# A change to a kernel

A Trainium2 kernel in Tile for eight cores. Each change is traced through the code before it is run; then its result is given, and at the end why.

## The inputs

From the reference program:

~~~python
kernel_name = 'mk_vit_tower_d1_tok_img768_r4_74b2d3'
~~~

The reference program's inputs, by name, type and shape, before any split over the cores:

~~~text
x: bfloat16 [128, 3, 128, 128]
L0_tok_conv_w: bfloat16 [196, 3, 3, 3]
L0_tok_conv_b: bfloat16 [196]
L0_tok_score_w: bfloat16 [3]
L0_tok_embed_w: bfloat16 [3, 192]
L0_tok_embed_b: bfloat16 [192]
L0_attn_Wq: bfloat16 [192, 256]
L0_attn_Wk: bfloat16 [192, 256]
L0_attn_Wv: bfloat16 [192, 256]
L0_attn_Wo: bfloat16 [256, 192]
L0_attn_Wg: bfloat16 [192, 192]
L0_ffn_router_w: bfloat16 [8, 192]
L0_ffn_router_b: bfloat16 [8]
L0_ffn_expert_w: bfloat16 [8, 192, 192]
L0_ffn_expert_b: bfloat16 [8, 192]
~~~

## The kernel

This version passes the check below.

~~~python
import ml_dtypes
import numpy as np
import concourse.bass as bass
import concourse.tile as tile
from concourse import mybir
F32 = mybir.dt.float32
BF = mybir.dt.bfloat16
F16 = mybir.dt.float16
ALU = mybir.AluOpType
AF = mybir.ActivationFunctionType
AX = mybir.AxisListType
PSUM = bass.MemoryType.PSUM
DRAM = bass.MemoryType.DRAM
NI = 16
S = 196
D = 192
HI = 34
LO = 6
TT = 98
W = 130
PL = W * W
NPX = 16384.0
CR = 1.5 * 2.0 ** 23
U16 = mybir.dt.uint16
QS = 2.0 ** 16
CB = 1.5 * 2.0 ** 24
CDD = 2.0 ** 24
I32 = mybir.dt.int32
GRP = 2
SMAX = 60.0
TG = 14
def input_shard_spec():
    return {"x": (("core_a", "core_b", "hbm"), None, None, None)}
def kernel(tc, ins, outs):
    nc = tc.nc
    out = outs[0]
    V, A, G, PE, SP = nc.vector, nc.scalar, nc.gpsimd, nc.tensor, nc.sync
    from contextlib import ExitStack
    with ExitStack() as es:
        cp = es.enter_context(tc.tile_pool(name="const", bufs=1))
        sp = es.enter_context(tc.tile_pool(name="work", bufs=2))
        ep_ = es.enter_context(tc.tile_pool(name="evp", bufs=1))
        hp = es.enter_context(tc.tile_pool(name="hpool", bufs=3))
        rlp = es.enter_context(tc.tile_pool(name="rlp", bufs=5))
        sm = es.enter_context(tc.tile_pool(name="small", bufs=3))
        pl = es.enter_context(tc.tile_pool(name="plog", bufs=3, space=PSUM))
        pld = es.enter_context(tc.tile_pool(name="plogd", bufs=2, space=PSUM))
        pa = es.enter_context(tc.tile_pool(name="pacc", bufs=1, space=PSUM))
        pm = es.enter_context(tc.tile_pool(name="pmisc", bufs=2, space=PSUM))
        dp = es.enter_context(tc.tile_pool(name="dram", bufs=1, space=DRAM))
        def psm(shape, dt=F32, name="pm"):
            return pm.tile(shape, dt, name=name, tag="pm")
        ctab = np.zeros((128, 998), np.float32)
        ctab[:, 802:998] = np.arange(S)[None, :]
        ctab[:, 0:128] = np.eye(128)
        ctab[0:98, 128:226] = (np.arange(98)[:, None] <= np.arange(98)[None, :])
        ctab[:, 226:260] = (HI - 1 - np.arange(HI))[None, :]
        ctab[:, 260:266] = (LO - 1 - np.arange(LO))[None, :]
        r_ = np.arange(128) % 32
        ctab[:, 566:572] = (r_[:, None] % LO == np.arange(LO)[None, :]) & (r_ < 5 * LO)[:, None]
        ctab[:, 268] = (r_ >= 3 * LO) & (r_ < 4 * LO)
        ctab[:, 269] = (r_ >= 4 * LO) & (r_ < 5 * LO)
        for v in range(3):
            ctab[:, 572 + v] = (r_ >= v * LO) & (r_ < (v + 1) * LO)
        p_ = np.arange(128) % 64
        ctab[:, 576:704] = 1.0
        ctab[:, 270] = (p_ < 63)
        ctab[:, 271] = (p_ == 63)
        one_row = (p_ == 63)[:, None]
        ctab[:, 272:370] = np.where(one_row, -CB, 0.0)
        ctab[:, 370:468] = np.where(one_row, (97 - np.arange(98) - 48)[None, :] / 128.0, 0.0)
        ctab[:, 468:566] = np.where(one_row, CB, 0.0)
        ctab[:, 704:802] = np.where(one_row, CDD, 0.0)
        seltab = np.zeros((8, 8 * 97), np.float32)
        for e in range(8):
            seltab[e, e * 97:(e + 1) * 97] = 1.0
        ct_d = nc.inline_tensor(ctab, name="ctab_k")
        sl_d = nc.inline_tensor(seltab, name="seltab_k")
        ct = cp.tile([128, 998], F32, name="ct")
        SP.dma_start(ct[:], ct_d[:, :])
        cw = cp.tile([98, 2, 28], BF, name="cw")
        A.dma_start(cw[:, :, 0:27], ins["L0_tok_conv_w"].rearrange("(j p) c a b -> p j (c a b)", p=98))
        A.dma_start(cw[:, :, 27:28], ins["L0_tok_conv_b"].rearrange("(j p o) -> p j o", p=98, o=1))
        scw = cp.tile([128, 3], BF, name="scw")
        A.dma_start(scw[:], ins["L0_tok_score_w"].rearrange("(o c) -> o c", o=1).to_broadcast([128, 3]))
        xall = cp.tile([128, NI, 3, W], BF, name="xall")
        NIM = 2
        im = [cp.tile([128, 64 * W], BF, name=f"im{k}") for k in range(NIM)]
        xp = [dp.tile([3, PL], BF, name=f"xp{k}") for k in range(NI)]
        zrow = cp.tile([3, 2, W], BF, name="zrow")
        V.memset(zrow[:], 0.0)
        V.memset(xall[:, :, :, 0:1], 0.0)
        V.memset(xall[:, :, :, 129:130], 0.0)
        on_d = nc.inline_tensor(np.ones((5, 64 * W), ml_dtypes.bfloat16), name="ones_k")
        for k in range(NIM):
            for g in range(4):
                A.dma_start(im[k][32 * g + 27:32 * g + 32, :], on_d[:, :])
        def load_x(i0, i1):
            for c in range(3):
                SP.dma_start(xall[:, i0:i1, c, 1:129], ins["x"][i0:i1, c].rearrange("i y x -> y i x"))
        load_x(0, 1)
        load_x(1, 4)
        load_x(4, NI)
        def load_image(i):
            load_im(xp[i], xall[:, i], im[i % NIM])
        def load_im(xpad, xsrc, t):
            p3 = xpad[:].rearrange("c (y x) -> c y x", x=W)
            SP.dma_start(p3[:, 0:130:129, :], zrow[:])
            SP.dma_start(p3[:, 1:129, :].rearrange("c y x -> y c x"), xsrc)
            for hh in range(2):
                for k in range(2):
                    for c in range(3):
                        src = bass.AP(xpad[:].tensor, xpad[:].offset + c * PL + 64 * hh * W, [[W, 3], [1, 3], [1, 64 * W - 2]])
                        q0 = 64 * hh + 32 * k + 9 * c
                        SP.dma_start(t[q0:q0 + 9, 0:64 * W - 2], src)
        load_image(0)
        slf = cp.tile([8, 776], F32, name="slf")
        SP.dma_start(slf[:], sl_d[:, :])
        ident = cp.tile([128, 128], BF, name="ident")
        V.tensor_copy(ident[:], ct[:, 0:128])
        nbias = cp.tile([128, 1], F32, name="nbias")
        V.memset(nbias[:], 1.0 - CDD)
        T34 = cp.tile([128, 2, 5, 98], BF, name="T34")
        V.tensor_copy(T34[:], ct[:, 272:468].rearrange("p (a c) -> p a c", a=2).unsqueeze(2).to_broadcast([128, 2, 5, 98]))
        W4 = cp.tile([128, S], F32, name="W4")
        V.tensor_copy(W4[:, 0:98], ct[:, 468:566])
        V.tensor_copy(W4[:, 98:196], ct[:, 704:802])
        cps = psm([128, S], name="cps")
        for g in range(4):
            for j in range(2):
                PE.matmul(cps[32 * g:32 * g + 28, j * 98:(j + 1) * 98], cw[:, j, :], ident[0:98, 0:98], start=True, stop=True)
        for g in range(4):
            r0 = slice(32 * g, 32 * g + 28)
            if g % 2 == 0:
                V.tensor_copy(W4[r0, 0:98], cps[r0, 98:196])
                V.tensor_copy(W4[r0, 98:196], cps[r0, 0:98])
            else:
                V.tensor_scalar(out=W4[r0, 98:196], in0=cps[r0, 98:196], scalar1=-1.0, scalar2=None, op0=ALU.mult)
        wsb = sm.tile([98, 2, 2], F32, name="wsb")
        for j in range(2):
            V.tensor_reduce(out=wsb[:, j, 0:1], in_=cw[:, j, 0:27], axis=AX.X, op=ALU.add, apply_absolute_value=True)
            V.tensor_reduce(out=wsb[:, j, 1:2], in_=cw[:, j, 27:28], axis=AX.X, op=ALU.add, apply_absolute_value=True)
        wmx = sm.tile([98, 2], F32, name="wmx")
        V.tensor_tensor(out=wmx[:], in0=wsb[:, 0, :], in1=wsb[:, 1, :], op=ALU.max)
        bw = cp.tile([128, 2], F32, name="bw")
        for k in range(2):
            bps = psm([128, 98], name="bps")
            PE.matmul(bps[:], wmx[:, k:k + 1].to_broadcast([98, 128]), ct[0:98, 0:98], start=True, stop=True)
            V.tensor_reduce(out=bw[:, k:k + 1], in_=bps[:], axis=AX.X, op=ALU.max)
        wtab = [cp.tile([128, S], BF, name=f"wtab{k}") for k in range(2)]
        qsc = cp.tile([128, NI], F32, name="qsc")
        xmx = cp.tile([128, NI], F32, name="xmx")
        def bounds(i0, i1, mx=None):
            n = i1 - i0
            if mx is None:
                mx = sm.tile([128, NI], F32, name="mx")
                V.tensor_reduce(out=mx[:, 0:n], in_=xall[:, i0:i1].rearrange("p i c x -> p i (c x)"), axis=AX.X, op=ALU.max, apply_absolute_value=True)
            mT = psm([NI, 128], name="mT")
            PE.transpose(mT[0:n, :], mx[:, 0:n], ct[:, 0:128])
            gx = sm.tile([NI, 1], F32, name="gx")
            V.tensor_reduce(out=gx[0:n], in_=mT[0:n, :], axis=AX.X, op=ALU.max)
            gd = sm.tile([NI, NI], F32, name="gd")
            V.tensor_scalar(out=gd[0:n, 0:n], in0=ct[0:n, 0:n], scalar1=gx[0:n], scalar2=None, op0=ALU.mult)
            gp = psm([128, NI], name="gpb")
            PE.matmul(gp[:, 0:n], ct[0:n, 576:704], gd[0:n, 0:n], start=True, stop=True)
            V.tensor_copy(xmx[:, i0:i1], gp[:, 0:n])
            q = qsc[:, i0:i1]
            V.tensor_scalar(out=q, in0=xmx[:, i0:i1], scalar1=bw[:, 0:1], scalar2=bw[:, 1:2], op0=ALU.mult, op1=ALU.add)
            V.tensor_scalar(out=q, in0=q, scalar1=1e-30, scalar2=1e30, op0=ALU.max, op1=ALU.min)
            V.tensor_scalar(out=q.bitcast(I32), in0=q.bitcast(I32), scalar1=0x7F800000, scalar2=None, op0=ALU.bitwise_and)
            V.reciprocal(q, q)
            V.tensor_scalar(out=q, in0=q, scalar1=QS, scalar2=None, op0=ALU.mult)
            V.tensor_scalar(out=q, in0=q, scalar1=ct[:, 270:271], scalar2=ct[:, 271:272], op0=ALU.mult, op1=ALU.add)
        def scale_tables(i):
            G.tensor_scalar(out=wtab[i % 2][:], in0=W4[:], scalar1=qsc[:, i:i + 1], scalar2=0.0, op0=ALU.mult, op1=ALU.add)
        bounds(0, 1)
        scale_tables(0)
        idh = cp.tile([128, 128], F16, name="idh")
        V.tensor_copy(idh[:], ct[:, 0:128])
        dscore = cp.tile([128, 3, 128], BF, name="dscore")
        for c in range(3):
            V.tensor_tensor(out=dscore[:, c, :], in0=ident[:], in1=scw[:, c:c + 1].to_broadcast([128, 128]), op=ALU.mult)
        cmask = cp.tile([98, 98], BF, name="cmask")
        V.tensor_copy(cmask[:], ct[0:98, 128:226])
        sel = cp.tile([8, 8, 97], BF, name="sel")
        V.tensor_copy(sel[:], slf[:].rearrange("p (e m) -> p e m", e=8))
        mhalf = cp.tile([128, 2], F32, name="mhalf")
        V.memset(mhalf[:], -0.5)
        wq = cp.tile([96, 2, 256], BF, name="wq")
        wk = cp.tile([96, 2, 256], BF, name="wk")
        wv = cp.tile([96, 2, 256], BF, name="wv")
        wg = cp.tile([96, 2, 192], BF, name="wg")
        wo = cp.tile([128, 2, 192], BF, name="wo")
        A.dma_start(wq[:], ins["L0_attn_Wq"].rearrange("(k p) m -> p k m", p=96))
        A.dma_start(wk[:], ins["L0_attn_Wk"].rearrange("(k p) m -> p k m", p=96))
        A.dma_start(wv[:], ins["L0_attn_Wv"].rearrange("(k p) m -> p k m", p=96))
        A.dma_start(wg[:], ins["L0_attn_Wg"].rearrange("(k p) m -> p k m", p=96))
        A.dma_start(wo[:], ins["L0_attn_Wo"].rearrange("(k p) m -> p k m", p=128))
        rwn = cp.tile([8, 192], BF, name="rwn")
        A.dma_start(rwn[:], ins["L0_ffn_router_w"][:, :])
        wen = cp.tile([96, 16, 192], BF, name="wen")
        A.dma_start(wen[:], ins["L0_ffn_expert_w"].rearrange("e (k p) h -> p (e k) h", p=96))
        hiC = cp.tile([128, HI, 64], BF, name="hiC")
        loC = cp.tile([128, 64, LO], BF, name="loC")
        vlb = [cp.tile([128, 64, 32], BF, name=f"vl{k}") for k in range(2)]
        wo2 = cp.tile([128, 2, 192], BF, name="wo2")
        ebB = cp.tile([98, 192], BF, name="ebB")
        A.dma_start(ebB[:], ins["L0_tok_embed_b"].rearrange("(o d) -> o d", o=1).to_broadcast([98, 192]))
        feb = cp.tile([128, 3, 192], BF, name="feb")
        A.dma_start(feb[:].rearrange("p a d -> p (a d)"), ins["L0_tok_embed_w"].rearrange("(o c) d -> o (c d)", o=1).to_broadcast([128, 576]))
        femb = cp.tile([128, 194], F32, name="femb")
        wr = cp.tile([97, 2, 8], BF, name="wr")
        A.dma_start(wr[96:97, 0, :], ins["L0_ffn_router_b"].rearrange("(o e) -> o e", o=1))
        we = cp.tile([97, 2, 8, 192], BF, name="we")
        A.dma_start(we[96:97, 0, :, :], ins["L0_ffn_expert_b"].rearrange("(o e) d -> o e d", o=1))
        NP2 = 2
        vx = [cp.tile([98, 2, 4, 65], F16, name=f"vx{k}") for k in range(NP2)]
        xT2 = [cp.tile([97, 2, S], F16, name=f"xT2{k}") for k in range(NP2)]
        nsh = cp.tile([128, NI, 128], BF, name="nsh")
        cz = cp.tile([98, NI, 2], F32, name="cz")
        fl = cp.tile([128, 1], I32, name="fl")
        def prep_bound():
            G.memset(nsh[:], 0.0)
            G.memset(cz[:], 1.0)
            mx = sm.tile([128, NI], F32, name="mx")
            for a in range(1, NI, 3):
                V.tensor_reduce(out=mx[:, a:a + 3], in_=xall[:, a:a + 3].rearrange("p i c x -> p i (c x)"), axis=AX.X, op=ALU.max, apply_absolute_value=True)
                yield
            yield
            bounds(1, NI, mx[:, 1:NI])
            sab = sm.tile([128, 1], F32, name="sab")
            V.tensor_reduce(out=sab[:], in_=scw[:], axis=AX.X, op=ALU.add, apply_absolute_value=True)
            fb = sm.tile([128, 1], F32, name="fb")
            V.tensor_reduce(out=fb[:], in_=xmx[:], axis=AX.X, op=ALU.max)
            V.tensor_tensor(out=fb[:], in0=fb[:], in1=sab[:], op=ALU.mult)
            V.tensor_scalar(out=fl[:], in0=fb[:], scalar1=SMAX, scalar2=None, op0=ALU.is_gt)
            yield
        def prep_rest():
            for k in range(2):
                G.memset(vlb[k][:], 0.0)
            G.tensor_copy(hiC[:], ct[:, 226:260].unsqueeze(2).to_broadcast([128, HI, 64]))
            G.tensor_copy(loC[:], ct[:, 260:266].unsqueeze(1).to_broadcast([128, 64, LO]))
            for k in range(NP2):
                G.memset(vx[k][:], 1.0)
                G.memset(xT2[k][:], 1.0)
            G.tensor_scalar(out=wo2[:], in0=wo[:], scalar1=0.5, scalar2=None, op0=ALU.mult)
            yield
            for e in range(8):
                eps_ = yield from pt([96, 2, 192], BF, name="eps")
                for kc in range(2):
                    for dc in range(2):
                        PE.transpose(eps_[:, kc, dc * 96:(dc + 1) * 96], wen[:, e * 2 + dc, kc * 96:(kc + 1) * 96], ident[0:96, 0:96])
                yield
                A.copy(we[0:96, :, e, :], eps_[:])
                rel()
                yield
            rps = yield from pt([96, 2, 8], BF, name="rps")
            for kc in range(2):
                PE.transpose(rps[:, kc, :], rwn[:, kc * 96:(kc + 1) * 96], ident[0:8, 0:8])
            yield
            A.copy(wr[0:96], rps[:])
            rel()
            yield
            V.tensor_scalar(out=femb[:, 0:192], in0=feb[:, 0, :], scalar1=ct[:, 572:573], scalar2=None, op0=ALU.mult)
            for v in range(1, 3):
                V.scalar_tensor_tensor(out=femb[:, 0:192], in0=feb[:, v, :], scalar=ct[:, 572 + v:573 + v], in1=femb[:, 0:192], op0=ALU.mult, op1=ALU.add)
            V.tensor_copy(femb[:, 192:194], ct[:, 268:270])
        def ln_stats(h, pfx):
            st = sm.tile([98, 2, 6], F32, name=pfx + "st")
            mv = sm.tile([98, 2, 2], F32, name=pfx + "mv")
            for t in range(2):
                V.bn_stats(st[:, t, :], h[:, t, :])
                V.bn_aggr(mv[:, t, :], st[:, t, :])
            rs = sm.tile([98, 2], F32, name=pfx + "rs")
            ve = sm.tile([98, 2], F32, name=pfx + "ve")
            V.tensor_scalar(out=ve[:], in0=mv[:, :, 1], scalar1=1e-5, scalar2=None, op0=ALU.add)
            G.tensor_tensor(out=rs[:], in0=ve[:], in1=mhalf[0:98, :], op=ALU.pow)
            return mv, rs
        def ln_nb(mv, rs, pfx):
            nb = sm.tile([98, 2], F32, name=pfx + "nb")
            V.scalar_tensor_tensor(out=nb[:], in0=mv[:, :, 0], scalar=-1.0, in1=rs[:], op0=ALU.mult, op1=ALU.mult)
            return nb
        def ln_apply(h, xn, rs, nb):
            for t in range(2):
                G.tensor_scalar(out=xn[:, t, :], in0=h[:, t, :], scalar1=rs[:, t:t + 1], scalar2=nb[:, t:t + 1], op0=ALU.mult, op1=ALU.add)
        live = [0]
        def pt(shape, dt=F32, name="pm"):
            while live[0] >= 2:
                yield
            live[0] += 1
            return psm(shape, dt, name)
        def rel():
            live[0] -= 1
        st_a, st_b, mines = {}, {}, {}
        def stage_a(i, bufs=None):
            imt, wt_i, mw = bufs or (im[i % NIM], wtab[i % 2], sp.tile([128, 128], F32, name="mw"))
            st_a[i] = mw
            for n in range(13):
                y0, nt = 5 * n, min(5, 64 - 5 * n)
                pd = [pld.tile([128, 5, 98], F32, name="ld") for _ in range(2)]
                pb = [pl.tile([128, 5, 98], F32, name="lb") for _ in range(2)]
                rws = [slice(64 * hh, 64 * hh + 64) for hh in range(2)]
                for q in range(nt):
                    for hh in range(2):
                        y = y0 + q
                        PE.matmul(pd[hh][:, q, :], imt[rws[hh], y * W:y * W + 128], wt_i[rws[hh], 98:196], start=True, stop=True)
                for q in range(nt):
                    for hh in range(2):
                        y = y0 + q
                        PE.matmul(pb[hh][:, q, :], imt[rws[hh], y * W:y * W + 128], wt_i[rws[hh], 0:98], start=(q == 0), stop=False)
                for a in range(2):
                    for hh in range(2):
                        y = y0 + nt - 1
                        PE.matmul(pb[hh][:, 0:nt, :], imt[rws[hh], y * W:y * W + 128], T34[rws[hh], a, 0:nt, :], start=False, stop=(a == 1))
                for hh in range(2):
                    rl = rlp.tile([128, 5, 98], F32, name="rl")
                    A.activation(out=rl[:, 0:nt, :], in_=pd[hh][:, 0:nt, :], func=AF.Relu, bias=nbias[:])
                    for q in range(nt):
                        jk = rlp.tile([128, 98], BF, name="jk")
                        ti = 2 * (y0 + q) + hh
                        V.tensor_tensor_reduce(out=jk[:], in0=pb[hh][:, q, :], in1=rl[:, q, :], scale=1.0, scalar=-3.0e38,
                                               op0=ALU.add, op1=ALU.max, accum_out=mw[:, ti:ti + 1])
                        if q == 2 and hh == 0 and n % 2 == 1:
                            yield
                    yield
        def stage_b(i, hf):
            xt = xall[:, i]
            mw = st_a[i]
            if hf == 0:
                rg = yield from pt([128, 4, 128], name="rg")
                for c in range(3):
                    PE.matmul(rg[:, c, :], xt[:, c, 1:129], ident[:], start=True, stop=True)
                for c in range(3):
                    PE.matmul(rg[:, 3, :], xt[:, c, 1:129], dscore[:, c, :], start=(c == 0), stop=False)
                PE.matmul(rg[:, 3, :], ident[:], nsh[:, i, :], start=False, stop=True)
                yield
                vv = sp.tile([128, 4, 64, 2], BF, name="vv")
                ef = sp.tile([128, 64, 2], F32, name="ef")
                A.activation(out=ef[:], in_=rg[:, 3, :].rearrange("p (g r) -> p r g", g=2), func=AF.Exp)
                yield
                rgs = sp.tile([128, 3, 64, 2], BF, name="rgs")
                A.copy(rgs[:], rg[:, 0:3, :].rearrange("p c (g r) -> p c r g", g=2))
                rel()
                yield
                G.tensor_tensor(out=vv[:, 0:3, :, :], in0=rgs[:], in1=ef[:].unsqueeze(1).to_broadcast([128, 3, 64, 2]), op=ALU.mult)
                G.tensor_scalar(out=vv[:, 3, :, :], in0=ef[:], scalar1=1.0, scalar2=0.0, op0=ALU.mult, op1=ALU.add)
                acc = pa.tile([128, 4 * HI], F32, name="acc")
                st_b[i] = (vv, acc)
                yield
            vv, acc = st_b[i]
            mh = mw[:, 64 * hf:64 * hf + 64]
            t1 = sm.tile([128, 64], F32, name="t1")
            G.tensor_scalar(out=t1[:], in0=mh, scalar1=1.0, scalar2=CR, op0=ALU.mult, op1=ALU.add)
            kk = sm.tile([128, 64], F32, name="kk")
            G.tensor_scalar(out=kk[:], in0=t1[:], scalar1=1.0, scalar2=-CR, op0=ALU.mult, op1=ALU.add)
            wd = sm.tile([128, 64], F32, name="wd")
            G.tensor_tensor(out=wd[:], in0=mh, in1=kk[:], op=ALU.subtract)
            par = sm.tile([128, 64], U16, name="par")
            V.tensor_scalar(out=par[:], in0=t1[:].bitcast(U16).rearrange("p (t k) -> p t k", k=2)[:, :, 0], scalar1=1, scalar2=None, op0=ALU.bitwise_and)
            G.tensor_scalar(out=kk[:], in0=wd[:], scalar1=128.0 / LO, scalar2=(48.0 - 0.5 * (LO - 1)) / LO, op0=ALU.mult, op1=ALU.add)
            hi17 = sm.tile([128, 64], F32, name="hi17")
            G.tensor_scalar(out=hi17[:], in0=kk[:], scalar1=CR, scalar2=CR, op0=ALU.add, op1=ALU.subtract)
            yield
            hb = sm.tile([128, 64], BF, name="hb")
            lb = sm.tile([128, 64], BF, name="lb")
            G.tensor_scalar(out=wd[:], in0=wd[:], scalar1=128.0, scalar2=48.0, op0=ALU.mult, op1=ALU.add)
            V.scalar_tensor_tensor(out=hb[:], in0=par[:], scalar=17.0, in1=hi17[:], op0=ALU.mult, op1=ALU.add)
            V.scalar_tensor_tensor(out=lb[:], in0=hi17[:], scalar=-float(LO), in1=wd[:], op0=ALU.mult, op1=ALU.add)
            yield
            ho = sp.tile([128, HI, 64], BF, name="ho")
            vl = vlb[hf][:, :, 0:30].rearrange("p t (v l) -> p v t l", l=LO)
            V.tensor_tensor(out=vl[:, 4, :, :], in0=lb[:].unsqueeze(2).to_broadcast([128, 64, LO]), in1=loC[:], op=ALU.is_equal)
            V.tensor_tensor(out=ho[:], in0=hb[:].unsqueeze(1).to_broadcast([128, HI, 64]), in1=hiC[:], op=ALU.is_equal)
            yield
            vvf = vv[:].rearrange("p c r g -> p c (r g)")[:, :, 64 * hf:64 * hf + 64]
            for v in range(4):
                G.tensor_tensor(out=vl[:, v, :, :], in0=vl[:, 4, :, :], in1=vvf[:, v, :].unsqueeze(2).to_broadcast([128, 64, LO]), op=ALU.mult)
                yield
            for _ in range(3):
                yield
            vlf = vlb[hf]
            for t4 in range(16):
                PE.matmul(acc[:], vlf[:, 4 * t4:4 * t4 + 4, :].rearrange("p t v -> p (t v)"), ho[:, :, 4 * t4:4 * t4 + 4].rearrange("p h t -> p t h"),
                          start=(hf == 0 and t4 == 0), stop=(hf == 1 and t4 == 15))
                if t4 % 2 == 1:
                    yield
        def stage_c(i):
            acc = st_b[i][1]
            accs = sp.tile([128, HI], F32, name="accs")
            for c in range(4):
                A.copy(accs[32 * c:32 * c + 32, :], acc[32 * c:32 * c + 32, HI * c:HI * c + HI])
            yield
            ax = sp.tile([128, HI, LO], F32, name="ax")
            V.tensor_tensor(out=ax[:], in0=accs[:].unsqueeze(2).to_broadcast([128, HI, LO]),
                            in1=ct[:, 566:572].unsqueeze(1).to_broadcast([128, HI, LO]), op=ALU.mult)
            axf = ax[:].rearrange("p h l -> p (h l)")
            yield
            yield
            F = yield from pt([98, 2, 194], name="F")
            for t in range(2):
                PE.matmul(F[:, t, :], axf[:, 4 + t * 102:4 + t * 102 + 98], femb[:], start=True, stop=True)
            yield
            yield
            dn = sm.tile([98, 2, 1], F32, name="dn")
            pr = sm.tile([98, 2, 1], F32, name="pr")
            V.tensor_scalar(out=dn[:], in0=F[:, :, 193:194], scalar1=-1.0, scalar2=NPX, op0=ALU.mult, op1=ALU.add)
            V.tensor_scalar(out=pr[:], in0=F[:, :, 193:194], scalar1=1.0, scalar2=None, op0=ALU.min)
            V.tensor_tensor(out=dn[:], in0=dn[:], in1=cz[:, i, :].unsqueeze(2), op=ALU.mult)
            V.tensor_tensor(out=dn[:], in0=dn[:], in1=F[:, :, 192:193], op=ALU.add)
            rd = sm.tile([98, 2, 1], F32, name="rd")
            V.reciprocal(rd[:], dn[:])
            yield
            h = hp.tile([98, 2, 192], F32, name="h")
            hp_ = sp.tile([98, 2, 192], F32, name="hp")
            for t in range(2):
                A.activation(out=hp_[:, t, :], in_=F[:, t, 0:192], func=AF.Copy, scale=rd[:, t, :])
            rel()
            yield
            for t in range(2):
                V.scalar_tensor_tensor(out=h[:, t, :], in0=ebB[:], scalar=pr[:, t, :], in1=hp_[:, t, :], op0=ALU.mult, op1=ALU.add)
            mv, rs = ln_stats(h, "a")
            yield
            yield
            yield
            nb = ln_nb(mv, rs, "a")
            yield
            xn = sp.tile([98, 2, 192], F16, name="xn")
            ln_apply(h, xn, rs, nb)
            yield
            yield
            yield
            yield
            xTp = yield from pt([96, 2, S], F16, name="xTp")
            for t in range(2):
                for kc in range(2):
                    PE.transpose(xTp[:, kc, t * 98:(t + 1) * 98], xn[:, t, kc * 96:(kc + 1) * 96], idh[0:98, 0:98])
            yield
            xT = sp.tile([96, 2, S], F16, name="xT")
            A.copy(xT[:], xTp[:])
            rel()
            yield
            yield
            qk = []
            for nm, wt in (("q", wq), ("k", wk)):
                qp = yield from pt([128, 2, S], name=nm + "p")
                for m in range(2):
                    for kc in range(2):
                        PE.matmul(qp[:, m, :], wt[:, kc, m * 128:(m + 1) * 128], xT[:, kc, :], start=(kc == 0), stop=(kc == 1))
                yield
                u = sp.tile([128, 2, S], F32, name=nm + "u")
                A.activation(out=u[:], in_=qp[:], func=AF.Relu, scale=-1.0)
                A.activation(out=u[:], in_=u[:], func=AF.Exp, scale=-1.0)
                yield
                qt = sp.tile([128, 2, S], BF, name=nm + "t")
                V.scalar_tensor_tensor(out=qt[:], in0=qp[:], scalar=0.0, in1=u[:], op0=ALU.max, op1=ALU.add)
                rel()
                yield
                qk.append(qt)
            qT, kT = qk
            vxi = vx[i % NP2]
            vp = yield from pt([98, 2, 256], name="vp")
            for t in range(2):
                for kc in range(2):
                    PE.matmul(vp[:, t, :], xT[:, kc, t * 98:(t + 1) * 98], wv[:, kc, :], start=(kc == 0), stop=(kc == 1))
            yield
            A.copy(vxi[:, :, :, 0:64], vp[:].rearrange("p t (h d) -> p t h d", h=4))
            rel()
            yield
            gp_ = yield from pt([98, 2, 192], name="gp")
            for t in range(2):
                for kc in range(2):
                    PE.matmul(gp_[:, t, :], xT[:, kc, t * 98:(t + 1) * 98], wg[:, kc, :], start=(kc == 0), stop=(kc == 1))
            yield
            tg = hp.tile([98, 2, 192], F16, name="tg")
            A.activation(out=tg[:], in_=gp_[:], func=AF.Tanh, scale=0.5)
            rel()
            yield
            am = sp.tile([98, 4, 3, 98], BF, name="am")
            for hh in range(4):
                ap_ = yield from pt([98, 3, 98], name="ap")
                pr0 = 64 * (hh % 2)
                m = hh // 2
                PE.matmul(ap_[:, 0:2, :].rearrange("p a b -> p (a b)"), kT[pr0:pr0 + 64, m, 0:98], qT[pr0:pr0 + 64, m, :], start=True, stop=True)
                PE.matmul(ap_[:, 2, :], kT[pr0:pr0 + 64, m, 98:196], qT[pr0:pr0 + 64, m, 98:196], start=True, stop=True)
                yield
                A.copy(am[:, hh, :, :], ap_[:])
                rel()
                yield
            yield
            for blk in (0, 2):
                G.tensor_tensor(out=am[:, :, blk, :], in0=am[:, :, blk, :], in1=cmask[:].unsqueeze(1).to_broadcast([98, 4, 98]), op=ALU.mult)
                yield
            yield
            yield
            o = sp.tile([98, 2, 4, 64], F16, name="o")
            for t in range(2):
                nm = yield from pt([98, 4, 65], name="nm")
                for hh in range(4):
                    if t == 0:
                        PE.matmul(nm[:, hh, :], am[:, hh, 0, :], vxi[:, 0, hh, :], start=True, stop=True)
                    else:
                        PE.matmul(nm[:, hh, :], am[:, hh, 1, :], vxi[:, 0, hh, :], start=True, stop=False)
                        PE.matmul(nm[:, hh, :], am[:, hh, 2, :], vxi[:, 1, hh, :], start=False, stop=True)
                yield
                rr = sm.tile([98, 4, 1], F32, name="rr")
                V.tensor_scalar(out=rr[:], in0=nm[:, :, 64:65], scalar1=1e-6, scalar2=None, op0=ALU.max)
                V.reciprocal(rr[:], rr[:])
                yield
                for hh in range(4):
                    A.activation(out=o[:, t, hh, :], in_=nm[:, hh, 0:64], func=AF.Copy, scale=rr[:, hh, :])
                rel()
                yield
            yield
            oTp = yield from pt([128, 2, S], F16, name="oTp")
            of = o[:].rearrange("p t h d -> p t (h d)")
            for t in range(2):
                for m in range(2):
                    PE.transpose(oTp[:, m, t * 98:(t + 1) * 98], of[:, t, m * 128:(m + 1) * 128], idh[0:98, 0:98])
            yield
            oT = sp.tile([128, 2, S], F16, name="oT")
            A.copy(oT[:], oTp[:])
            rel()
            yield
            yield
            ao = yield from pt([98, 2, 192], name="ao")
            for t in range(2):
                for m in range(2):
                    PE.matmul(ao[:, t, :], oT[:, m, t * 98:(t + 1) * 98], wo2[:, m, :], start=(m == 0), stop=(m == 1))
            yield
            ga = sp.tile([98, 2, 192], F32, name="ga")
            V.scalar_tensor_tensor(out=ga[:], in0=tg[:], scalar=1.0, in1=ao[:], op0=ALU.add, op1=ALU.mult)
            rel()
            yield
            h2 = hp.tile([98, 2, 192], F32, name="h2")
            G.tensor_tensor(out=h2[:], in0=h[:], in1=ga[:], op=ALU.add)
            yield
            yield
            yield
            mv, rs = ln_stats(h2, "b")
            yield
            yield
            yield
            nb = ln_nb(mv, rs, "b")
            yield
            xm = sp.tile([98, 2, 192], F16, name="xm")
            ln_apply(h2, xm, rs, nb)
            yield
            yield
            yield
            yield
            xTp2 = yield from pt([96, 2, S], F16, name="xTp2")
            for t in range(2):
                for kc in range(2):
                    PE.transpose(xTp2[:, kc, t * 98:(t + 1) * 98], xm[:, t, kc * 96:(kc + 1) * 96], idh[0:98, 0:98])
            yield
            x2 = xT2[i % NP2]
            A.copy(x2[0:96], xTp2[:])
            rel()
            yield
            yield
            rp = yield from pt([98, 2, 8], name="rp")
            for t in range(2):
                PE.matmul(rp[:, t, :], x2[0:97, 0, t * 98:(t + 1) * 98], wr[0:97, 0, :], start=True, stop=False)
                PE.matmul(rp[:, t, :], x2[0:96, 1, t * 98:(t + 1) * 98], wr[0:96, 1, :], start=False, stop=True)
            yield
            t8 = sm.tile([98, 2, 8], F32, name="t8")
            for t in range(2):
                V.max(t8[:, t, :], rp[:, t, :])
            ex = sm.tile([98, 2, 8], F32, name="ex")
            V.tensor_tensor(out=ex[:], in0=rp[:], in1=t8[:, :, 0:1].to_broadcast([98, 2, 8]), op=ALU.subtract)
            mk = sm.tile([98, 2, 8], F32, name="mk")
            V.tensor_tensor(out=mk[:], in0=rp[:], in1=t8[:, :, 1:2].to_broadcast([98, 2, 8]), op=ALU.is_ge)
            rel()
            yield
            A.activation(out=ex[:], in_=ex[:], func=AF.Exp)
            yield
            V.tensor_tensor(out=mk[:], in0=mk[:], in1=ex[:], op=ALU.mult)
            zz = sm.tile([98, 2], F32, name="zz")
            V.tensor_reduce(out=zz[:], in_=ex[:], axis=AX.X, op=ALU.add)
            sz = sm.tile([98, 2], F32, name="sz")
            V.tensor_reduce(out=sz[:], in_=mk[:], axis=AX.X, op=ALU.add)
            V.scalar_tensor_tensor(out=sz[:], in0=zz[:], scalar=1e-9, in1=sz[:], op0=ALU.mult, op1=ALU.add)
            V.reciprocal(sz[:], sz[:])
            wt_ = sm.tile([98, 2, 8], F16, name="wt")
            V.tensor_tensor(out=wt_[:], in0=mk[:], in1=sz[:].unsqueeze(2).to_broadcast([98, 2, 8]), op=ALU.mult)
            yield
            yield
            wTp = yield from pt([8, S], F16, name="wTp")
            for t in range(2):
                PE.transpose(wTp[:, t * 98:(t + 1) * 98], wt_[:, t, :], idh[0:98, 0:98])
            yield
            wT = sp.tile([8, S], F16, name="wT")
            A.copy(wT[:], wTp[:])
            rel()
            yield
            yield
            xs = sp.tile([97, 2, 8, S], F16, name="xs")
            for ep in range(4):
                wBp = yield from pt([97, 2, S], name="wBp")
                for e2 in range(2):
                    PE.matmul(wBp[:, e2, :], sel[:, 2 * ep + e2, :], wT[:], start=True, stop=True)
                yield
                wB = sp.tile([97, 2, S], F16, name="wB")
                A.copy(wB[:], wBp[:])
                rel()
                yield
                for kc in range(2):
                    E_ = V if kc == 1 and ep % 2 == 0 else G
                    E_.tensor_tensor(out=xs[:, kc, 2 * ep:2 * ep + 2, :], in0=x2[:, kc:kc + 1, :].to_broadcast([97, 2, S]), in1=wB[:], op=ALU.mult)
            yield
            yield
            mo = yield from pt([98, 2, 192], name="mo")
            for t in range(2):
                for e in range(8):
                    PE.matmul(mo[:, t, :], xs[0:97, 0, e, t * 98:(t + 1) * 98], we[0:97, 0, e, :], start=(e == 0), stop=False)
                    PE.matmul(mo[:, t, :], xs[0:96, 1, e, t * 98:(t + 1) * 98], we[0:96, 1, e, :], start=False, stop=(e == 7))
                    if e % 4 == 3:
                        yield
            if i % GRP == 0:
                mines[0] = sp.tile([98, GRP, 2, 192], BF, name="mine")
            mine = mines[0]
            mos = sp.tile([98, 2, 192], F32, name="mos")
            A.copy(mos[:], mo[:])
            rel()
            yield
            G.tensor_tensor(out=mine[:, i % GRP, :, :], in0=mos[:], in1=h2[:], op=ALU.add)
            yield
            yield
            if i % GRP == GRP - 1:
                evt = ep_.tile([128, 8, GRP * 384], BF, name="ev")
                ev = evt[0:98]
                with tc.collective(replica_groups=[list(range(8))], shared_outs=[ev], sems=1) as cc:
                    (recv,) = cc.sems
                    mf = mine[:].rearrange("p a t d -> p (a t d)")
                    inc = cc.remote_dma_broadcast_einops(ev, mf, remote_sem=recv, repeat="R p f -> S p R f")
                    cc.wait_inc(recv, inc, acquire=[ev])
                i0 = i - GRP + 1
                for a in range(GRP):
                    dst = out.rearrange("(r j) (t p) d -> j p r t d", r=8, p=98)[i0 + a]
                    srcv = ev.rearrange("p r (a t d) -> a p r t d", a=GRP, t=2)[a]
                    for t in range(2):
                        SP.dma_start(dst[:, :, t], srcv[:, :, t])
        def row_maxima():
            xq = dp.tile([3, PL], BF, name="xq")
            mem = ep_.tile([128, 8, GRP * 384], BF, name="ev")
            memf = mem[:].rearrange("p a b -> p (a b)")
            used = [0]
            def carve(n, dt=BF):
                k = n * (2 if dt == F32 else 1)
                v = memf[:, used[0]:used[0] + k]
                used[0] += k
                return v.bitcast(dt) if dt != BF else v
            xc = carve(3 * W).rearrange("p (c x) -> p c x", x=W)
            t1 = carve(128, F32)
            sv = carve(128, F32)
            par = carve(128, U16)
            sc = carve(128).rearrange("p (r g) -> p r g", g=2)
            svi = carve(128)
            mx = carve(S, F32)
            mB = carve(S)
            dg = carve(98, F32)[0:98]
            tot = carve(128, F32)
            part = carve(128, F32)
            mwq = carve(128, F32)
            with tc.For_i(0, NI, 1) as iv:
                xi = xall[:, bass.ds(iv, 1)].rearrange("p o c x -> p (o c) x")
                V.tensor_copy(xc, xi)
                load_im(xq, xc, im[1])
                qc = sm.tile([128, 1], F32, name="qc")
                V.tensor_copy(qc[:], qsc[:, bass.ds(iv, 1)])
                G.tensor_scalar(out=wtab[1][:], in0=W4[:], scalar1=qc[:], scalar2=0.0, op0=ALU.mult, op1=ALU.add)
                for _ in stage_a(-1, (im[1], wtab[1], mwq)):
                    pass
                mw = st_a[-1]
                V.tensor_scalar(out=t1, in0=mw[:], scalar1=1.0, scalar2=CR, op0=ALU.mult, op1=ALU.add)
                V.tensor_scalar(out=sv, in0=t1, scalar1=1.0, scalar2=-CR, op0=ALU.mult, op1=ALU.add)
                V.tensor_tensor(out=sv, in0=mw[:], in1=sv, op=ALU.subtract)
                V.tensor_scalar(out=par, in0=t1.bitcast(U16).rearrange("p (t k) -> p t k", k=2)[:, :, 0], scalar1=1, scalar2=None, op0=ALU.bitwise_and)
                V.tensor_scalar(out=sv, in0=sv, scalar1=-128.0, scalar2=147.0, op0=ALU.mult, op1=ALU.add)
                V.scalar_tensor_tensor(out=sv, in0=par, scalar=-98.0, in1=sv, op0=ALU.mult, op1=ALU.add)
                sp_ = psm([128, 128], name="msc")
                for c in range(3):
                    PE.matmul(sp_[:], xc[:, c, 1:129], dscore[:, c, :], start=(c == 0), stop=(c == 2))
                V.tensor_copy(sc, sp_[:].rearrange("p (g r) -> p r g", g=2))
                scf = sc.rearrange("p r g -> p (r g)")
                V.tensor_copy(svi, sv)
                for g in range(S // TG):
                    oh = sp.tile([128, TG, 128], BF, name="ho")
                    V.tensor_tensor(out=oh[:], in0=svi.unsqueeze(1).to_broadcast([128, TG, 128]),
                                    in1=ct[:, 802 + g * TG:802 + (g + 1) * TG].unsqueeze(2).to_broadcast([128, TG, 128]), op=ALU.is_equal)
                    V.tensor_tensor(out=oh[:], in0=oh[:], in1=scf.unsqueeze(1).to_broadcast([128, TG, 128]), op=ALU.mult)
                    V.tensor_reduce(out=mx[:, g * TG:(g + 1) * TG], in_=oh[:], axis=AX.X, op=ALU.max)
                mm = sm.tile([98, 2], F32, name="mm")
                for t in range(2):
                    mT = psm([98, 128], name="mmT")
                    PE.transpose(mT[:], mx[:, t * 98:(t + 1) * 98], ct[:, 0:128])
                    V.tensor_reduce(out=mm[:, t:t + 1], in_=mT[:], axis=AX.X, op=ALU.max)
                    V.tensor_scalar(out=dg, in0=ct[0:98, 0:98], scalar1=mm[:, t:t + 1], scalar2=None, op0=ALU.mult)
                    mb = psm([128, 98], name="mmb")
                    PE.matmul(mb[:], ct[0:98, 576:704], dg, start=True, stop=True)
                    V.tensor_copy(mB[:, t * 98:(t + 1) * 98], mb[:])
                V.tensor_scalar(out=mm[:], in0=mm[:], scalar1=0.0, scalar2=None, op0=ALU.max)
                ce = sm.tile([98, 2], F32, name="ce")
                A.activation(out=ce[:], in_=mm[:], func=AF.Exp, scale=-1.0)
                V.tensor_copy(cz[:, bass.ds(iv, 1), :].rearrange("p o t -> p (o t)"), ce[:])
                V.memset(tot, 0.0)
                for g in range(S // TG):
                    oh = sp.tile([128, TG, 128], BF, name="ho")
                    V.tensor_tensor(out=oh[:], in0=svi.unsqueeze(1).to_broadcast([128, TG, 128]),
                                    in1=ct[:, 802 + g * TG:802 + (g + 1) * TG].unsqueeze(2).to_broadcast([128, TG, 128]), op=ALU.is_equal)
                    V.tensor_tensor(out=oh[:], in0=oh[:], in1=mB[:, g * TG:(g + 1) * TG].unsqueeze(2).to_broadcast([128, TG, 128]), op=ALU.mult)
                    V.tensor_reduce(out=part, in_=oh[:].rearrange("p s t -> p t s"), axis=AX.X, op=ALU.add)
                    V.tensor_tensor(out=tot, in0=tot, in1=part, op=ALU.add)
                V.tensor_scalar(out=nsh[:, bass.ds(iv, 1), :].rearrange("p o (g r) -> p (o r) g", g=2), in0=tot.rearrange("p (r g) -> p r g", g=2),
                                scalar1=-1.0, scalar2=None, op0=ALU.mult)
        from itertools import chain
        active = []
        def step():
            for o_ in list(active):
                if next(o_, "end") == "end":
                    active.remove(o_)
        with tc.manual_schedule(engines={mybir.EngineType.PE, mybir.EngineType.Activation, mybir.EngineType.DVE, mybir.EngineType.Pool}):
            for i in range(NI):
                if i == 0:
                    active.append(prep_bound())
                elif i + 1 < NI:
                    load_image(i + 1)
                for r_, _ in enumerate(stage_a(i)):
                    if r_ == 9 and i == 0:
                        flag = nc.values_load(fl[0:1, 0:1], min_val=0, max_val=1)
                        with tc.If(flag):
                            row_maxima()
                        load_image(1)
                        active.append(prep_rest())
                    if r_ == 6 + 9 * (i == 0) and i + 1 < NI:
                        scale_tables(i + 1)
                    if r_ == 17:
                        active.append(stage_b(i, 0))
                    if r_ == 2 and i > 0:
                        active.append(chain(stage_b(i - 1, 1), stage_c(i - 1)))
                    step()
            active.append(chain(stage_b(NI - 1, 1), stage_c(NI - 1)))
            while active:
                step()
~~~

## The check

Each version is built for the chip and then run in the instruction-level simulator with its race detector on. The run must end, and the outputs must be finite and agree with the reference within bounds. A version can fail by a data race, a semaphore race, a deadlock, NaN or inf, wrong values, a read of memory that it has not written, or a refusal by the build. The simulator fills memory that was never written with NaN and refuses most reads of bytes that still belong to an earlier tile. Tile gives a tile its slot at its first write; tiles of one tag take their slots in the order in which the code first writes them, while other ready work may be reordered; a deadlock over slots is found when the kernel is built.

## Change 1, to the kernel above

~~~diff
--- before.py
+++ after.py
@@ -1,4 +1,3 @@
-import ml_dtypes
 import numpy as np
 import concourse.bass as bass
 import concourse.tile as tile
@@ -91,29 +90,31 @@
         V.memset(zrow[:], 0.0)
         V.memset(xall[:, :, :, 0:1], 0.0)
         V.memset(xall[:, :, :, 129:130], 0.0)
-        on_d = nc.inline_tensor(np.ones((5, 64 * W), ml_dtypes.bfloat16), name="ones_k")
-        for k in range(NIM):
-            for g in range(4):
-                A.dma_start(im[k][32 * g + 27:32 * g + 32, :], on_d[:, :])
+        G.memset(im[0][:, 0:32 * W], 1.0)
+        V.memset(im[0][:, 32 * W:64 * W], 1.0)
+        G.memset(im[1][:], 1.0)
         def load_x(i0, i1):
             for c in range(3):
                 SP.dma_start(xall[:, i0:i1, c, 1:129], ins["x"][i0:i1, c].rearrange("i y x -> y i x"))
         load_x(0, 1)
-        load_x(1, 4)
-        load_x(4, NI)
         def load_image(i):
             load_im(xp[i], xall[:, i], im[i % NIM])
-        def load_im(xpad, xsrc, t):
+        def load_im(xpad, xsrc, t, parts=1):
             p3 = xpad[:].rearrange("c (y x) -> c y x", x=W)
             SP.dma_start(p3[:, 0:130:129, :], zrow[:])
             SP.dma_start(p3[:, 1:129, :].rearrange("c y x -> y c x"), xsrc)
-            for hh in range(2):
-                for k in range(2):
-                    for c in range(3):
-                        src = bass.AP(xpad[:].tensor, xpad[:].offset + c * PL + 64 * hh * W, [[W, 3], [1, 3], [1, 64 * W - 2]])
-                        q0 = 64 * hh + 32 * k + 9 * c
-                        SP.dma_start(t[q0:q0 + 9, 0:64 * W - 2], src)
-        load_image(0)
+            n = 64 // parts
+            for pc in range(parts):
+                ln = n * W - (2 if pc == parts - 1 else 0)
+                for hh in range(2):
+                    for k in range(2):
+                        for c in range(3):
+                            src = bass.AP(xpad[:].tensor, xpad[:].offset + c * PL + (64 * hh + n * pc) * W, [[W, 3], [1, 3], [1, ln]])
+                            q0 = 64 * hh + 32 * k + 9 * c
+                            SP.dma_start(t[q0:q0 + 9, n * pc * W:n * pc * W + ln], src)
+        load_im(xp[0], xall[:, 0], im[0], 4)
+        load_x(1, 4)
+        load_x(4, NI)
         slf = cp.tile([8, 776], F32, name="slf")
         SP.dma_start(slf[:], sl_d[:, :])
         ident = cp.tile([128, 128], BF, name="ident")
@@ -191,28 +192,28 @@
         wv = cp.tile([96, 2, 256], BF, name="wv")
         wg = cp.tile([96, 2, 192], BF, name="wg")
         wo = cp.tile([128, 2, 192], BF, name="wo")
-        A.dma_start(wq[:], ins["L0_attn_Wq"].rearrange("(k p) m -> p k m", p=96))
-        A.dma_start(wk[:], ins["L0_attn_Wk"].rearrange("(k p) m -> p k m", p=96))
-        A.dma_start(wv[:], ins["L0_attn_Wv"].rearrange("(k p) m -> p k m", p=96))
-        A.dma_start(wg[:], ins["L0_attn_Wg"].rearrange("(k p) m -> p k m", p=96))
-        A.dma_start(wo[:], ins["L0_attn_Wo"].rearrange("(k p) m -> p k m", p=128))
+        SP.dma_start(wq[:], ins["L0_attn_Wq"].rearrange("(k p) m -> p k m", p=96))
+        SP.dma_start(wk[:], ins["L0_attn_Wk"].rearrange("(k p) m -> p k m", p=96))
+        SP.dma_start(wv[:], ins["L0_attn_Wv"].rearrange("(k p) m -> p k m", p=96))
+        SP.dma_start(wg[:], ins["L0_attn_Wg"].rearrange("(k p) m -> p k m", p=96))
+        SP.dma_start(wo[:], ins["L0_attn_Wo"].rearrange("(k p) m -> p k m", p=128))
         rwn = cp.tile([8, 192], BF, name="rwn")
-        A.dma_start(rwn[:], ins["L0_ffn_router_w"][:, :])
+        SP.dma_start(rwn[:], ins["L0_ffn_router_w"][:, :])
         wen = cp.tile([96, 16, 192], BF, name="wen")
-        A.dma_start(wen[:], ins["L0_ffn_expert_w"].rearrange("e (k p) h -> p (e k) h", p=96))
+        SP.dma_start(wen[:], ins["L0_ffn_expert_w"].rearrange("e (k p) h -> p (e k) h", p=96))
         hiC = cp.tile([128, HI, 64], BF, name="hiC")
         loC = cp.tile([128, 64, LO], BF, name="loC")
         vlb = [cp.tile([128, 64, 32], BF, name=f"vl{k}") for k in range(2)]
         wo2 = cp.tile([128, 2, 192], BF, name="wo2")
         ebB = cp.tile([98, 192], BF, name="ebB")
-        A.dma_start(ebB[:], ins["L0_tok_embed_b"].rearrange("(o d) -> o d", o=1).to_broadcast([98, 192]))
+        SP.dma_start(ebB[:], ins["L0_tok_embed_b"].rearrange("(o d) -> o d", o=1).to_broadcast([98, 192]))
         feb = cp.tile([128, 3, 192], BF, name="feb")
-        A.dma_start(feb[:].rearrange("p a d -> p (a d)"), ins["L0_tok_embed_w"].rearrange("(o c) d -> o (c d)", o=1).to_broadcast([128, 576]))
+        SP.dma_start(feb[:].rearrange("p a d -> p (a d)"), ins["L0_tok_embed_w"].rearrange("(o c) d -> o (c d)", o=1).to_broadcast([128, 576]))
         femb = cp.tile([128, 194], F32, name="femb")
         wr = cp.tile([97, 2, 8], BF, name="wr")
-        A.dma_start(wr[96:97, 0, :], ins["L0_ffn_router_b"].rearrange("(o e) -> o e", o=1))
+        SP.dma_start(wr[96:97, 0, :], ins["L0_ffn_router_b"].rearrange("(o e) -> o e", o=1))
         we = cp.tile([97, 2, 8, 192], BF, name="we")
-        A.dma_start(we[96:97, 0, :, :], ins["L0_ffn_expert_b"].rearrange("(o e) d -> o e d", o=1))
+        SP.dma_start(we[96:97, 0, :, :], ins["L0_ffn_expert_b"].rearrange("(o e) d -> o e d", o=1))
         NP2 = 2
         vx = [cp.tile([98, 2, 4, 65], F16, name=f"vx{k}") for k in range(NP2)]
         xT2 = [cp.tile([97, 2, S], F16, name=f"xT2{k}") for k in range(NP2)]
@@ -721,12 +722,12 @@
                     active.remove(o_)
         with tc.manual_schedule(engines={mybir.EngineType.PE, mybir.EngineType.Activation, mybir.EngineType.DVE, mybir.EngineType.Pool}):
             for i in range(NI):
-                if i == 0:
-                    active.append(prep_bound())
-                elif i + 1 < NI:
+                if 0 < i and i + 1 < NI:
                     load_image(i + 1)
                 for r_, _ in enumerate(stage_a(i)):
-                    if r_ == 9 and i == 0:
+                    if r_ == 5 and i == 0:
+                        active.append(prep_bound())
+                    if r_ == 13 and i == 0:
                         flag = nc.values_load(fl[0:1, 0:1], min_val=0, max_val=1)
                         with tc.If(flag):
                             row_maxima()
~~~

### Trace

1. Hunks in order.
 - The `ml_dtypes` import goes, and with it the table `ones_k` and its eight Activation DMAs.
 - `im[0]` and `im[1]` are filled with 1.0 by Pool and Vector memsets.
 - `load_im` gains `parts`; image 0 is loaded in four pieces, and `load_x(1, 4)` and `load_x(4, NI)` move behind it.
 - The weight DMAs from `wq` to `we[96:97]` move from the Activation queue to the SP queue.
 - `prep_bound()` is appended at `r_ == 5` of image 0 instead of before its loop.
 - The flag load, the `tc.If` with `row_maxima()`, `load_image(1)` and `prep_rest()` move from `r_ == 9` to `r_ == 13`. Among the places touched there are `fl`, `qsc`, `wtab`, and the PSUM tags `ld` (2 slots), `lb` (3 slots) and `pm` (2 slots).

2. Import. The only use printed was `np.ones((5, 64 * W), ml_dtypes.bfloat16)`, which is removed too. No name is left dangling.

3. Memsets. `G.memset(im[0][:, 0:32 * W], 1.0)` covers columns 0 to 4159 and the Vector memset covers 4160 to 8319; `im[1]` is covered whole by Pool. All are SBUF writes, legal for both engines. The image DMAs then overwrite rows 32g+0 to 32g+26, so rows 27 to 31 of each group keep the value 1, as `ones_k` gave. Each memset and the later DMA touch the same tile, so the write-after-write is tracked and gets a wait. Columns 8318 and 8319 hold 1.0; the largest read is 63*130+128 = 8318 exclusive, so they are never used.

4. `parts=4`. n = 16 and ln = 2080, 2080, 2080, 2078. Destination ranges are 0:2080, 2080:4160, 4160:6240 and 6240:8318, with no gap before 8318. Source, last trip: row 64+48 = 112, plus 2 rows, plus column step 2, plus 2077 gives 114*130+2+2077 = 16899, the last element of PL = 16900. First trip, hh = 0, pc = 0: up to 2*130+2+2079 = 2341, inside the plane. With `parts=1`, ln = 8318 as before. In bounds, and the values are unchanged.

5. `load_x` order. `load_im(xp[0], xall[:, 0], ...)` reads image 0, loaded by `load_x(0, 1)`, and the border columns, set by the two Vector memsets. Images 1 to 15 are loaded in program order before `prep_bound` reads them. Nothing is read early.

6. Weight DMAs on SP. They are plain copies without cast, and the destinations are constants first written here. Tile makes the semaphores for consumers from tracked accesses. No wait by hand is tied to the Activation queue. Only timing moves.

7. Is `fl` written before `values_load`? `prep_bound` yields five times in its loop (a = 1, 4, 7, 10, 13), once more, then runs `bounds(1, NI, ...)` and writes `fl`. Appended at 5, its first `next` is in the step of r_ = 5; the five loop yields fall at 5 to 9, the extra one at 10, and `bounds` and `fl` are emitted at 11. The load at 13 follows. `scale_tables(1)` comes at r_ = 15, after `qsc[:, 1]` is written. That order holds.

8. Does `prep_rest` still come ahead of its readers? Its first part (`vlb`, `hiC`, `loC`, `vx`, `xT2`, `wo2`) runs at r_ = 13, and `stage_b(0, 0)` is appended at 17. Its transposes take about 18 further steps, to r_ = 31, and `femb` lands at the start of image 1. `stage_c(0)` starts only after `stage_b(0, 1)`, itself appended at r_ = 2 of image 1 and some 18 steps long. `pt` sees at most two live holders. This closes.

9. Where is `stage_a(0)` suspended at r_ = 13? Its yields are one at each `hh` end, plus one at `q == 2 and hh == 0 and n % 2 == 1`. Counted:
 - n = 0: 0, 1.
 - n = 1: 2 (middle), 3, 4.
 - n = 2: 5, 6.
 - n = 3: 7, 8, 9.
 - n = 4: 10, 11.
 - n = 5: 12 (middle), 13 (end of hh = 0), 14 (end of hh = 1).
 The old point, 9, is the end of hh = 1 of n = 3: every `pd` and `pb` of that trip had been read. The new point, 13, is after hh = 0 of n = 5. At that moment the matmuls of both halves are already emitted, while `A.activation(... in_=pd[1] ...)` and the `tensor_tensor_reduce` calls on `pb[1]` are still to come, after the `tc.If`.

10. What does the block inside the `If` need? `row_maxima` runs `stage_a(-1, ...)`, which uses the same pools. `pld` has `bufs=2`. Its n = 0 writes `pd[0]` at q = 0, hh = 0, then `pd[1]` at q = 0, hh = 1. Of the two `ld` slots, that of n = 5's `pd[0]` can be free, its activation having been emitted before the `If`. The other holds n = 5's `pd[1]`, whose last reader stands behind the `If`.
 So the inner `pd[0]` takes the free slot and the inner `pd[1]` finds none.

11. Can either slot come free? The inner `pd[0]` is released by the inner activation of hh = 0, which needs all five q matmuls of hh = 0. Those from q = 1 on stand behind the blocked hh = 1, q = 0 matmul on PE, and PE is in `tc.manual_schedule`, so its code order stands. The outer `pd[1]` is released by an Activation instruction behind the whole block; Activation is in manual order too, and an `If` block is scheduled as a discrete unit that outer instructions cannot enter. Each side needs the other first: a cycle.

12. Does the flag's value matter? The block is traced and scheduled at build whatever the flag says, so a false flag on the drawn inputs does not avoid it. `lb` with three slots would do for the first inner pair alone: one held, two free.

13. Weighing. Memset rows, piecewise load, queue moves, flag order and `prep_rest` order all close. The one fault is the `If` placed between the two halves of n = 5, with both `ld` slots needed inside while one is held by a reader behind the block. It is independent of schedule and inputs, and is met at build, before any simulation. The forecast is a slot deadlock reported by the build.

Verdict before the run: it deadlocks (chance of passing: 4 in 100).

### Result

The version deadlocked.

~~~text
concourse.bass_interp.DeadlockException: Deadlock detected!
Tile ld_706 (needed by I-673, BassTileConditionalBlock from kernel.py::732) is waiting for a slot of tag 'ld' (without tag= or offset=, a tile's tag is its name) of pool 'plogd' (bufs=2); only 1 of that tag's slots is held (by ld_620), but this control-flow block can't start until as many are free as its body uses.
If the tiles on a line above must be live at the same time, raise bufs= for their tag or give some of them another tag.
Core 0, ins I-1535, InstDMACopy from kernel.py::114 deadlocked waiting for instruction I-1350, InstMatmult from kernel.py::315 to complete in instruction I-1535
Core 0, ins I-1535, InstDMACopy from kernel.py::114 deadlocked waiting for instruction I-872, InstMatmult from kernel.py::307 to complete in instruction I-1535
Core 0, ins I-1535, InstDMACopy from kernel.py::114 deadlocked waiting for instruction I-1086, InstMatmult from kernel.py::311 to complete in instruction I-1535
Core 0, ins I-1535, InstDMACopy from kernel.py::114 deadlocked waiting for instruction I-784, InstMatmult from kernel.py::315 to complete in instruction I-1535
Core 0, ins I-1535, InstDMACopy from kernel.py::114 deadlocked waiting for instruction I-1300, InstMatmult from kernel.py::311 to complete in instruction I-1535
Core 0, ins I-1535, InstDMACopy from kernel.py::114 deadlocked waiting for instruction I-822, InstMatmult from kernel.py::307 to complete in instruction I-1535
Core 0, ins I-1535, InstDMACopy from kernel.py::114 deadlocked waiting for instruction I-1074, InstMatmu
~~~

## Trying a fix

Step 10 found it: the message's `ld_620` is the outer `pd[1]` of n = 5, and `ld_706` belongs to the `tc.If` body, so one of `plogd`'s two slots is held. The repair must enter at a trip's end after `fl` is emitted at 11; that is `r_ == 14`.

~~~diff
--- before.py
+++ after.py
@@ -728,5 +728,5 @@
                     if r_ == 5 and i == 0:
                         active.append(prep_bound())
-                    if r_ == 13 and i == 0:
+                    if r_ == 14 and i == 0:
                         flag = nc.values_load(fl[0:1, 0:1], min_val=0, max_val=1)
                         with tc.If(flag):
~~~

At 14 both halves of n = 5 have emitted their readers, so the `ld` and `lb` slots can all drain before the `If`. `prep_bound` has ended at 12, so no `pm` tile is live. `load_image(1)` still precedes image 1, `scale_tables(1)` follows at 15, and the first part of `prep_rest` precedes `stage_b(0, 0)` at 17. Its `femb` moves one step later, still before `stage_c(0)`. The remaining risk is a fault in the early loads that the deadlock hid. Chance of passing: 92 in 100.

The patched version passed the check.

The pass confirms that a branch at `r_ == 14` clears the slot cycle. The patch cures the fault, adds no order beyond the later branch and drops no part of the change; it gives up one step of lead for `load_image(1)` and `prep_rest`. "must enter at a trip's end after `fl` is emitted at 11; that is `r_ == 14`" is too strong: appending `prep_bound` at 4 would permit 11, another place to mend, untested. The patched version was not run on a chip.

## Why change 1 failed

The rule that decides is the message's own: a control-flow block cannot start until as many slots of a tag are free as its body uses. So every outer tile first written ahead of the block that the body does not itself use, of a tag that the body needs in full, must have its last reader emitted ahead of the block too when that reader's engine is in manual order. The first kernel branched at `r_ == 9`, the end of n = 3, where every read of the `pd` pair stood before the `If`.

On a chip. The build stops while the instructions are being ordered, so no program exists and nothing reaches a chip.

The trace in hindsight. The forecast was right. Step 9 decided it by counting yields to 13 between the halves of n = 5; step 10 tied that to two `ld` slots.

Step 10 is false in "the inner `pd[0]` takes the free slot and the inner `pd[1]` finds none": the message says the block cannot start with one slot held, so no inner tile takes any. Step 11's "stand behind the blocked hh = 1, q = 0 matmul on PE" is false for the same reason; the block itself waits. Its other half, the outer `pd[1]` reader behind the block, holds.

Step 12's "`lb` with three slots would do" is false by the same rule: the inner loop uses all three and the outer `pb[1]` of n = 5 holds one, so the shortage is not in `ld` alone, though the printed message names only `ld`. The counts in steps 4, 7 and 8 recount correctly.

To carry over. When a control-flow block is moved into a generator's yield sequence under `tc.manual_schedule`, recount which half-iteration the new index falls in, and count, for each tag the block also uses, the slots of outer tiles that the block does not itself use and that still have a reader emitted after it. The slots left over must be as many as the block's body uses, since, apart from those of outer tiles that the body itself uses, they must be free before it starts.
